# Output stores split over two DMA queues, per-slot load and store semaphores, and batched register loads of batch and expert indices

A Trainium2 kernel in raw Bass, reviewed for correctness before it was run.

## The reference

~~~python
import numpy as np
import jax
import jax.numpy as jnp
def _softmax(x, axis=-1):
    return jax.nn.softmax(x, axis=axis)
def _gelu(x):
    return jax.nn.gelu(x, approximate=True)
def _silu(x):
    return jax.nn.silu(x)
def _sigmoid(x):
    return jax.nn.sigmoid(x)
def _layernorm(x, axis=-1, eps=1e-05):
    m = jnp.mean(x, axis=axis, keepdims=True)
    v = jnp.var(x, axis=axis, keepdims=True)
    return (x - m) / jnp.sqrt(v + eps)
def _scatter_add(tgt, idx, src, axis=0):
    return tgt.at[idx].add(src)
def _segment_sum(src, seg, n):
    return jax.ops.segment_sum(src, seg, n)
kernel_name = 'mk_cond_seq_d1_seqx_r4_557c2a'
def setup_inputs(seed: int=0):
    np.random.seed(seed)
    _w = jnp.asarray
    def _rec_inputs():
        import jax
        import jax.numpy as jnp
        _rk = jax.random.key(seed)
        x = -1.528e-05 + 0.9999 * jax.random.normal(jax.random.fold_in(_rk, 1), (64, 64, 512), jnp.float32)
        _lenS = 64 - jax.random.randint(jax.random.fold_in(_rk, 7), (64,), 0, max(1, 64 // 4) + 1, jnp.int32)
        _lenS2 = 64 - jax.random.randint(jax.random.fold_in(_rk, 8), (64,), 0, max(1, 64 // 4) + 1, jnp.int32)
        itok_B_1_2 = jax.random.randint(jax.random.fold_in(_rk, 11), (64,), 1, 3, jnp.int32)
        return (x, itok_B_1_2)
    x, itok_B_1_2 = _rec_inputs()
    def _L0_cond_setup():
        import jax, jax.numpy as jnp
        import numpy as np
        B, S, H = (8, 512, 512)
        BN = 256
        E = 3
        LN_EPS = 1e-05
        key = jax.random.key(seed)
        ks = jax.random.split(key, 8)
        stream = jax.random.randint(ks[0], (B,), 0, E, dtype=jnp.int32)
        hidden_states = jax.random.normal(ks[1], (B, S, H), dtype=jnp.float32)
        W_down = jax.random.normal(ks[2], (E, H, BN), dtype=jnp.float32) * 0.02
        b_down = jnp.zeros((E, BN), dtype=jnp.float32)
        W_up = jax.random.normal(ks[3], (E, BN, H), dtype=jnp.float32) * 0.02
        b_up = jnp.zeros((E, H), dtype=jnp.float32)
        ln_w = jnp.ones((E, H), dtype=jnp.float32)
        ln_b = jnp.zeros((E, H), dtype=jnp.float32)
        return {'stream': stream, 'hidden_states': hidden_states, 'W_down': W_down, 'b_down': b_down, 'W_up': W_up, 'b_up': b_up, 'ln_w': ln_w, 'ln_b': ln_b}
    _L0_cond_all = _L0_cond_setup()
    _L0_cond_in = {k: v for k, v in _L0_cond_all.items() if k in ('W_down', 'b_down', 'W_up', 'b_up', 'ln_w', 'ln_b')}
    del _L0_cond_all
    return {'x': x, 'itok_B_1_2': itok_B_1_2, 'L0_cond_W_down': _L0_cond_in['W_down'], 'L0_cond_b_down': _L0_cond_in['b_down'], 'L0_cond_W_up': _L0_cond_in['W_up'], 'L0_cond_b_up': _L0_cond_in['b_up'], 'L0_cond_ln_w': _L0_cond_in['ln_w'], 'L0_cond_ln_b': _L0_cond_in['ln_b']}
def reference(x, itok_B_1_2, L0_cond_W_down, L0_cond_b_down, L0_cond_W_up, L0_cond_b_up, L0_cond_ln_w, L0_cond_ln_b):
    import jax
    import jax.numpy as jnp
    def _L0_cond_ref(stream, hidden_states, W_down, b_down, W_up, b_up, ln_w, ln_b):
        import jax, jax.numpy as jnp
        import numpy as np
        B, S, H = (8, 512, 512)
        BN = 256
        E = 3
        LN_EPS = 1e-05
        Wd = W_down[stream]
        bd = b_down[stream]
        Wu = W_up[stream]
        bu = b_up[stream]
        g = ln_w[stream]
        b = ln_b[stream]
        residual = hidden_states
        h = jnp.einsum('bsh,bhk->bsk', hidden_states, Wd) + bd[:, None, :]
        h = jax.nn.gelu(h, approximate=False)
        h = jnp.einsum('bsk,bkh->bsh', h, Wu) + bu[:, None, :]
        h = residual + h
        mean = jnp.mean(h, axis=-1, keepdims=True)
        var = jnp.mean(jnp.square(h - mean), axis=-1, keepdims=True)
        h = (h - mean) * jax.lax.rsqrt(var + LN_EPS)
        return h * g[:, None, :] + b[:, None, :]
    x = _L0_cond_ref(itok_B_1_2, x, L0_cond_W_down, L0_cond_b_down, L0_cond_W_up, L0_cond_b_up, L0_cond_ln_w, L0_cond_ln_b)
    return x
_drawn_inputs = setup_inputs
def setup_inputs(seed=0):
    import zlib
    import numpy as np
    out = dict(_drawn_inputs(seed))
    spreads = {'L0_cond_b_down': (0.0, 0.413),
     'L0_cond_b_up': (0.0, 0.1),
     'L0_cond_ln_w': (1.0, 0.2),
     'L0_cond_ln_b': (0.0, 0.1)}
    factors = {}
    for name, (base, spread) in spreads.items():
        noise = np.random.default_rng([zlib.crc32(name.encode()), seed]).standard_normal(out[name].shape)
        drawn = base * np.exp(spread * noise) if base else spread * noise
        out[name] = jnp.asarray(drawn.astype(out[name].dtype))
    for name, factor in factors.items():
        out[name] = (out[name] * factor).astype(out[name].dtype)
    return out
~~~

## The kernel before

This version passed the check below.

~~~python
from contextlib import ExitStack
import concourse.bass as bass
from concourse import mybir
F32 = mybir.dt.float32
F32R = mybir.dt.float32r
I32 = mybir.dt.int32
ALU = mybir.AluOpType
ACT = mybir.ActivationFunctionType
P = 128
LN_EPS = 1e-5
def adapter_program(nc, x, itok, w_down, b_down, w_up, b_up, ln_w, ln_b, out):
    B, S, H = x.shape
    E, _, BN = w_down.shape
    assert 2 * S == P and H % P == 0 and BN % P == 0 and B & (B - 1) == 0
    KH = H // P
    KB = BN // P
    TILES = (B + E - 1) // 2
    SLOTS = 2 * TILES
    CODE = E * B
    RANGE = 256
    assert CODE <= RANGE and RANGE * SLOTS < 2 ** 24
    assert TILES % 4 == 1 and TILES > 8
    DEEP = 4
    STORE_LAG = 5
    PAR = 2
    with ExitStack() as ctx:
        def sb(name, shape, dt=F32):
            return ctx.enter_context(nc.sbuf_tensor(name, shape, dt))
        def ps(name, shape, dt=F32):
            return ctx.enter_context(nc.psum_tensor(name, shape, dt))
        def sem(name):
            return ctx.enter_context(nc.semaphore(name))
        ident = sb("ident", [P, P])
        ones_r = sb("ones_r", [P, P], F32R)
        half_neg = sb("half_neg", [P, 1])
        before = sb("before", [B, B])
        slot_row = sb("slot_row", [B, SLOTS])
        batch_col = sb("batch_col", [B, 1])
        ones_col = sb("ones_col", [B, 1])
        is_row1 = sb("is_row1", [P, 1])
        sign_row = sb("sign_row", [P, 1])
        wd = sb("wd", [P, E, KH, BN])
        wd_hi = sb("wd_hi", [P, E * KH * BN], F32R)
        wd_lo = sb("wd_lo", [P, E * KH * BN], F32R)
        wu = sb("wu", [P, E, KB, H])
        wu_hi = sb("wu_hi", [P, E * KB * H], F32R)
        wu_lo = sb("wu_lo", [P, E * KB * H], F32R)
        bd = sb("bd", [2, E * BN])
        bd_hi = sb("bd_hi", [2, E * BN], F32R)
        bd_rest = sb("bd_rest", [2, E * BN])
        bd_parts = sb("bd_parts", [P, E * BN], F32R)
        bu_rows = sb("bu_rows", [P, E * H])
        lnw_rows = sb("lnw_rows", [P, E * H])
        lnb_rows = sb("lnb_rows", [P, E * H])
        itok_all_i = sb("itok_all_i", [B, B], I32)
        itok_own_i = sb("itok_own_i", [B, 1], I32)
        itok_all = sb("itok_all", [B, B])
        itok_own = sb("itok_own", [B, 1])
        sort_a = sb("sort_a", [B, B])
        sort_b = sb("sort_b", [B, E, B])
        rank = sb("rank", [B, 1])
        count = sb("count", [B, E])
        pairs_i = sb("pairs_i", [B, E], I32)
        even = sb("even", [B, E])
        ahead = sb("ahead", [B, E])
        pos = sb("pos", [B, 1])
        code_col = sb("code_col", [B, 1])
        key_col = sb("key_col", [B, 1])
        onehot = sb("onehot", [B, SLOTS])
        key_row = sb("key_row", [1, SLOTS])
        key_filled = sb("key_filled", [1, SLOTS], I32)
        slot_code = sb("slot_code", [1, 1 + SLOTS], I32)
        slot_batch = sb("slot_batch", [1, SLOTS], I32)
        tile_expert = sb("tile_expert", [1, TILES], I32)
        slot_code_f = sb("slot_code_f", [1, 1 + SLOTS])
        slot_same = sb("slot_same", [1, SLOTS])
        slot_batch_f = sb("slot_batch_f", [1, SLOTS])
        slot_store = sb("slot_store", [1, SLOTS], I32)
        xs = sb("xs", [P, DEEP, H])
        xb = sb("xb", [P, DEEP, H])
        xT_hi = sb("xT_hi", [P, PAR, KH * P], F32R)
        xT_lo = sb("xT_lo", [P, PAR, KH * P], F32R)
        g = sb("g", [P, PAR, BN])
        gT_hi = sb("gT_hi", [P, PAR, KB * P], F32R)
        gT_lo = sb("gT_lo", [P, PAR, KB * P], F32R)
        r = sb("r", [P, DEEP, H])
        r_sum = sb("r_sum", [P, DEEP])
        r_nmean = sb("r_nmean", [P, DEEP])
        sq_junk = sb("sq_junk", [P, H])
        sq_sum = sb("sq_sum", [P, DEEP])
        var_eps = sb("var_eps", [P, DEEP])
        rstd = sb("rstd", [P, DEEP])
        normed = sb("normed", [P, PAR, H])
        scaled = sb("scaled", [P, PAR, H])
        res = sb("res", [P, DEEP, H])
        xT_ps = [ps(f"xT_ps{i}", [P, KH * P]) for i in range(PAR)]
        h_ps = [ps(f"h_ps{i}", [P, 512]) for i in range(PAR)]
        gT_ps = [ps(f"gT_ps{i}", [P, 512]) for i in range(PAR)]
        y_ps = [ps(f"y_ps{i}", [P, H]) for i in range(PAR)]
        key_ps = gT_ps[1]
        itok_in = sem("itok_in")
        wd_in = sem("wd_in")
        wu_in = sem("wu_in")
        bd_in = sem("bd_in")
        bu_in = sem("bu_in")
        lnw_in = sem("lnw_in")
        lnb_in = sem("lnb_in")
        const_raw = sem("const_raw")
        const_ready = sem("const_ready")
        sorting = sem("sorting")
        key_ready = sem("key_ready")
        slots_ready = sem("slots_ready")
        w_hi_ready = sem("w_hi_ready")
        w_lo_ready = sem("w_lo_ready")
        bd_step = sem("bd_step")
        x_in = [sem(f"x_in{i}") for i in range(PAR)]
        xT_ready = sem("xT_ready")
        xhi_ready = sem("xhi_ready")
        xlo_ready = sem("xlo_ready")
        h_ready = sem("h_ready")
        g_ready = sem("g_ready")
        gT_ready = sem("gT_ready")
        ghi_ready = sem("ghi_ready")
        glo_ready = sem("glo_ready")
        y_ready = sem("y_ready")
        xb_ready = sem("xb_ready")
        r_ready = sem("r_ready")
        nmean_ready = sem("nmean_ready")
        sq_ready = sem("sq_ready")
        var_ready = sem("var_ready")
        rstd_ready = sem("rstd_ready")
        normed_ready = sem("normed_ready")
        scaled_ready = sem("scaled_ready")
        res_ready = sem("res_ready")
        stored = [sem(f"stored{i}") for i in range(PAR)]
        def ds(start, n):
            return bass.ds(start, n)
        def loaded(eng, table, at, most):
            return nc.values_load(table[0:1, ds(at, 1)], engines=[eng.engine], min_val=0, max_val=most,
                                  skip_runtime_bounds_check_because="the sort clamps the experts, and so all codes")
        def expert_of(eng, t):
            return loaded(eng, tile_expert, t, E - 1)
        def landed_count(t, c):
            return 32 * (t // PAR + 1) if isinstance(t, int) else t * (32 // PAR) + 32 - (32 // PAR) * (c % PAR)
        def tiles(eng, step, first, last, unroll):
            whole = (last + 1 - first) // unroll
            with eng.Fori(0, whole) as k:
                for c in range(unroll):
                    step(k * unroll + (first + c), (first + c) % unroll)
            for t in range(first + whole * unroll, last + 1):
                step(t, t % unroll)
        block = ctx.enter_context(nc.Block())
        @block.sync
        def _(sp):
            sp.dma_start(itok_all_i[:], itok.rearrange("(a b) -> a b", a=1).broadcast_to([B, B])).then_inc(itok_in, 16)
            sp.dma_start(itok_own_i[:], itok.rearrange("(b a) -> b a", a=1)).then_inc(itok_in, 16)
            sp.wait_ge(slots_ready, 2)
            def load(t, c):
                for half in range(2):
                    b = loaded(sp, slot_batch, 2 * t + half, B - 1)
                    sp.dma_start(xs[half * S:(half + 1) * S, c % DEEP, :],
                                 x[ds(b, 1), :, :].rearrange("a s h -> (a s) h")).then_inc(x_in[c % PAR], 16)
            for t in range(DEEP):
                if t >= PAR:
                    sp.wait_ge(x_in[t % PAR], landed_count(t - PAR, t))
                load(t, t)
            def body(t, c):
                sp.wait_ge(xT_ready, t - DEEP + 1)
                sp.wait_ge(xb_ready, t - DEEP + 1)
                sp.wait_ge(x_in[c % PAR], landed_count(t - PAR, c))
                load(t, c)
            tiles(sp, body, DEEP, TILES - 1, 4)
        @block.gpsimd
        def _(pool):
            pool.memset(ident[:], 0.0).then_inc(const_raw, 1)
            pool.memset(before[:], 0.0).then_inc(const_raw, 1)
            pool.memset(half_neg[:], -0.5).then_inc(const_ready, 1)
            pool.memset(ones_col[:], 1.0).then_inc(const_ready, 1)
            pool.iota(slot_row[:], pattern=[[1, SLOTS]], base=0, channel_multiplier=0,
                      allow_small_or_imprecise_dtypes=True).then_inc(const_ready, 1)
            pool.iota(batch_col[:], pattern=[[0, 1]], base=0, channel_multiplier=1,
                      allow_small_or_imprecise_dtypes=True).then_inc(const_ready, 1)
            pool.iota(is_row1[0:2, :], pattern=[[0, 1]], base=0, channel_multiplier=1,
                      allow_small_or_imprecise_dtypes=True).then_inc(const_ready, 1)
            pool.iota(sign_row[0:2, :], pattern=[[0, 1]], base=1, channel_multiplier=-2,
                      allow_small_or_imprecise_dtypes=True).then_inc(const_ready, 1)
            pool.wait_ge(const_raw, 2)
            pool.affine_select(out=before[:], in_=before[:], compare_op=ALU.is_ge, fill=1.0, base=0,
                               pattern=[[1, B]], channel_multiplier=-1).then_inc(const_ready, 1)
            pool.affine_select(out=ident[:], in_=ident[:], compare_op=ALU.not_equal, fill=1.0, base=0,
                               pattern=[[-1, P]], channel_multiplier=1).then_inc(const_ready, 1)
            pool.wait_ge(slots_ready, 2)
            def add_bias(t, c):
                e = expert_of(pool, t)
                pool.wait_ge(x_in[c % PAR], landed_count(t, c))
                if not isinstance(t, int) or t >= DEEP:
                    pool.wait_ge(r_ready, t - DEEP + 1)
                pool.tensor_tensor(xb[:, c % DEEP, :], xs[:, c % DEEP, :], bu_rows[:, ds(e * H, H)],
                                   ALU.add).then_inc(xb_ready, 1)
            def power(t, c):
                pool.wait_ge(var_ready, t + 1)
                pool.tensor_tensor(rstd[:, c % DEEP:c % DEEP + 1], var_eps[:, c % DEEP:c % DEEP + 1], half_neg[:],
                                   ALU.pow).then_inc(rstd_ready, 1)
            def scale(t, c):
                e = expert_of(pool, t)
                pool.wait_ge(normed_ready, t + 1)
                if not isinstance(t, int) or t >= PAR:
                    pool.wait_ge(res_ready, t - PAR + 1)
                pool.tensor_tensor(scaled[:, c % PAR, :], normed[:, c % PAR, :], lnw_rows[:, ds(e * H, H)],
                                   ALU.mult).then_inc(scaled_ready, 1)
            pool.wait_ge(bu_in, 16)
            for t in range(4):
                add_bias(t, t)
            pool.wait_ge(lnw_in, 16)
            def body(t, c):
                power(t, c)
                scale(t, c)
                add_bias(t + 4, c)
            body(0, 0)
            tiles(pool, body, 1, TILES - 5, 4)
            for t in range(TILES - 4, TILES):
                power(t, t)
                scale(t, t)
        @block.scalar
        def _(act):
            act.dma_start(wd[:], w_down.rearrange("e (c p) n -> p e c n", p=P)).then_inc(wd_in, 16)
            act.dma_start(bd[:], b_down.rearrange("(a e) n -> a (e n)", a=1).broadcast_to([2, E * BN])).then_inc(bd_in, 16)
            act.dma_start(wu[:], w_up.rearrange("e (c p) n -> p e c n", p=P)).then_inc(wu_in, 16)
            for rows, vec, landed in ((bu_rows, b_up, bu_in), (lnw_rows, ln_w, lnw_in), (lnb_rows, ln_b, lnb_in)):
                act.dma_start(rows[:], vec.rearrange("(a e) h -> a (e h)", a=1).broadcast_to([P, E * H])).then_inc(landed, 16)
            def store(t, c):
                act.wait_ge(res_ready, t + 1)
                if not isinstance(t, int) or t >= PAR:
                    act.wait_ge(stored[c % PAR], landed_count(t - PAR, c))
                for half in range(2):
                    b = nc.values_load(slot_store[0:1, ds(2 * t + half, 1)], engines=[act.engine], min_val=0, max_val=B - 1,
                                       skip_runtime_bounds_check_because="the DMA checks it: beyond B - 1 it skips")
                    act.dma_start(out[ds(b, 1), :, :].rearrange("a s h -> (a s) h"),
                                  res[half * S:(half + 1) * S, c % DEEP, :],
                                  bounds_check="skip_entire_dma").then_inc(stored[c % PAR], 16)
            def x_hi(t, c):
                act.wait_ge(xT_ready, t + 1)
                act.copy(xT_hi[:, c % PAR, :], xT_ps[c % PAR][:]).then_inc(xhi_ready, 1)
            def gelu(t, c):
                act.wait_ge(h_ready, t + 1)
                act.activation(g[:, c % PAR, :], h_ps[c % PAR][:, 0:BN], ACT.Gelu).then_inc(g_ready, 1)
            def g_hi(t, c):
                act.wait_ge(gT_ready, t + 1)
                act.copy(gT_hi[:, c % PAR, :], gT_ps[c % PAR][:, 0:BN]).then_inc(ghi_ready, 1)
            def square(t, c):
                act.wait_ge(nmean_ready, t + 1)
                if not isinstance(t, int) or t >= 1:
                    act.wait_ge(sq_ready, t)
                act.activation(sq_junk[:], r[:, c % DEEP, :], ACT.Square, bias=r_nmean[:, c % DEEP:c % DEEP + 1],
                               accum_out=sq_sum[:, c % DEEP:c % DEEP + 1]).then_inc(sq_ready, 1)
            act.wait_ge(wd_in, 16)
            for e in range(E):
                act.copy(wd_hi[:, e * KH * BN:(e + 1) * KH * BN],
                         wd[:, e, :, :].rearrange("p c n -> p (c n)")).then_inc(w_hi_ready, 1)
            x_hi(0, 0)
            x_hi(1, 1)
            act.wait_ge(wu_in, 16)
            for e in range(E):
                act.copy(wu_hi[:, e * KB * H:(e + 1) * KB * H],
                         wu[:, e, :, :].rearrange("p c n -> p (c n)")).then_inc(w_hi_ready, 1)
            gelu(0, 0)
            x_hi(2, 2)
            def body(t, c):
                g_hi(t - 1, c + 3)
                gelu(t, c)
                x_hi(t + 2, c + 2)
                if not (isinstance(t, int) and t < 2):
                    square(t - 2, c + 2)
                if not (isinstance(t, int) and t < STORE_LAG):
                    store(t - STORE_LAG, c + 4 * DEEP - STORE_LAG)
            act.wait_ge(slots_ready, 3)
            for t in range(1, STORE_LAG + 2):
                body(t, t)
            tiles(act, body, STORE_LAG + 2, TILES - 3, 4)
            for t in range(TILES - 2, TILES + STORE_LAG):
                if t - 1 < TILES:
                    g_hi(t - 1, t - 1)
                if t < TILES:
                    gelu(t, t)
                if t - 2 < TILES:
                    square(t - 2, t - 2)
                store(t - STORE_LAG, t - STORE_LAG)
            for i in range(PAR):
                act.wait_ge(stored[i], 32 * len(range(i, TILES, PAR)))
        @block.vector
        def _(dve):
            steps = [0]
            def link(ins):
                steps[0] += 1
                ins.then_inc(sorting, 1)
                dve.wait_ge(sorting, steps[0])
            dve.memset(slot_code[0:1, 0:1], CODE)
            dve.memset(bd_parts[:].bitcast(F32), 0.0).then_inc(bd_step, 1)
            dve.memset(ones_r[:].bitcast(F32), 1.0).then_inc(bd_step, 1)
            dve.wait_ge(const_ready, 8)
            dve.wait_ge(itok_in, 32)
            dve.tensor_scalar(itok_all[:], itok_all_i[:], 0.0, float(E - 1), ALU.max, ALU.min)
            link(dve.tensor_scalar(itok_own[:], itok_own_i[:], 0.0, float(E - 1), ALU.max, ALU.min))
            dve.scalar_tensor_tensor(out=sort_a[:], in0=itok_all[:], scalar=itok_own[:], in1=before[:],
                                     op0=ALU.is_equal, op1=ALU.mult, accum_out=rank[:])
            for e in range(E - 1):
                last = dve.tensor_scalar(sort_b[:, e, :], itok_all[:], float(e), None, ALU.is_equal, ALU.add,
                                         accum_out=count[:, e:e + 1])
            link(last)
            link(dve.tensor_scalar(pairs_i[:, 0:E - 1], count[:, 0:E - 1], 0.5, 0.25, ALU.mult, ALU.add))
            link(dve.tensor_scalar(even[:, 0:E - 1], pairs_i[:, 0:E - 1], 2.0, None, ALU.mult))
            for e in range(E - 1):
                last = dve.tensor_scalar(ahead[:, e:e + 1], itok_own[:], float(e + 1), even[:, e:e + 1],
                                         ALU.is_ge, ALU.mult)
            dve.tensor_scalar(code_col[:], itok_own[:], float(B), batch_col[:], ALU.mult, ALU.add)
            link(last)
            link(dve.tensor_scalar(pos[:], rank[:], ahead[:, 0:1], ahead[:, 1:2], ALU.add, ALU.add))
            dve.tensor_scalar(key_col[:], pos[:], float(RANGE), code_col[:], ALU.mult, ALU.add)
            dve.tensor_scalar(onehot[:], slot_row[:], pos[:], None, ALU.is_equal).then_inc(key_ready, 1)
            dve.wait_ge(key_ready, 2)
            link(dve.tensor_copy(key_row[:], key_ps[0:1, 0:SLOTS]))
            link(dve.tensor_tensor_scan(key_filled[:], key_row[:], key_row[:], 0.0, ALU.max, ALU.max))
            link(dve.tensor_scalar(slot_code[:, 1:1 + SLOTS], key_filled[:], RANGE - 1, None, ALU.bitwise_and))
            dve.tensor_copy(slot_code_f[:], slot_code[:])
            dve.tensor_scalar(tile_expert[:], slot_code[:, 1:1 + SLOTS:2], B.bit_length() - 1, None,
                              ALU.logical_shift_right).then_inc(slots_ready, 1)
            link(dve.tensor_scalar(slot_batch[:], slot_code[:, 1:1 + SLOTS], B - 1, None, ALU.bitwise_and))
            dve.tensor_copy(slot_batch_f[:], slot_batch[:]).then_inc(slots_ready, 1)
            link(dve.tensor_tensor(slot_same[:], slot_code_f[:, 1:1 + SLOTS], slot_code_f[:, 0:SLOTS], ALU.is_equal))
            dve.scalar_tensor_tensor(out=slot_store[:], in0=slot_same[:], scalar=float(B), in1=slot_batch_f[:],
                                     op0=ALU.mult, op1=ALU.add).then_inc(slots_ready, 1)
            dve.wait_ge(bd_in, 16)
            dve.tensor_copy(bd_hi[:], bd[:]).then_inc(bd_step, 1)
            dve.tensor_scalar(bd_rest[:], bd[:], is_row1[0:2, :], None, ALU.mult).then_inc(bd_step, 1)
            dve.wait_ge(bd_step, 4)
            dve.scalar_tensor_tensor(out=bd_parts[0:2, :], in0=bd_hi[:].bitcast(F32), scalar=sign_row[0:2, :],
                                     in1=bd_rest[:], op0=ALU.mult, op1=ALU.add).then_inc(bd_step, 1)
            for e in range(E):
                n = KH * BN
                dve.wait_ge(w_hi_ready, e + 1)
                dve.tensor_tensor(wd_lo[:, e * n:(e + 1) * n], wd[:, e, :, :].rearrange("p c n -> p (c n)"),
                                  wd_hi[:, e * n:(e + 1) * n].bitcast(F32), ALU.subtract).then_inc(w_lo_ready, 1)
            def x_lo(t, c):
                dve.wait_ge(xhi_ready, t + 1)
                dve.tensor_tensor(xT_lo[:, c % PAR, :], xT_ps[c % PAR][:], xT_hi[:, c % PAR, :].bitcast(F32),
                                  ALU.subtract).then_inc(xlo_ready, 1)
            def g_lo(t, c):
                dve.wait_ge(ghi_ready, t + 1)
                dve.tensor_tensor(gT_lo[:, c % PAR, :], gT_ps[c % PAR][:, 0:BN], gT_hi[:, c % PAR, :].bitcast(F32),
                                  ALU.subtract).then_inc(glo_ready, 1)
            def residual(t, c):
                dve.wait_ge(y_ready, t + 1)
                dve.wait_ge(xb_ready, t + 1)
                dve.scalar_tensor_tensor(out=r[:, c % DEEP, :], in0=y_ps[c % PAR][:], scalar=1.0, in1=xb[:, c % DEEP, :],
                                         op0=ALU.mult, op1=ALU.add,
                                         accum_out=r_sum[:, c % DEEP:c % DEEP + 1]).then_inc(r_ready, 1)
                dve.wait_ge(r_ready, t + 1)
                dve.tensor_scalar(r_nmean[:, c % DEEP:c % DEEP + 1], r_sum[:, c % DEEP:c % DEEP + 1], -1.0 / H, None,
                                  ALU.mult).then_inc(nmean_ready, 1)
            def variance(t, c):
                dve.wait_ge(sq_ready, t + 1)
                dve.tensor_scalar(var_eps[:, c % DEEP:c % DEEP + 1], sq_sum[:, c % DEEP:c % DEEP + 1], 1.0 / H, LN_EPS,
                                  ALU.mult, ALU.add).then_inc(var_ready, 1)
            def normalise(t, c):
                dve.wait_ge(rstd_ready, t + 1)
                if not isinstance(t, int) or t >= PAR:
                    dve.wait_ge(scaled_ready, t - PAR + 1)
                dve.tensor_scalar(normed[:, c % PAR, :], r[:, c % DEEP, :], r_nmean[:, c % DEEP:c % DEEP + 1],
                                  rstd[:, c % DEEP:c % DEEP + 1], ALU.add, ALU.mult).then_inc(normed_ready, 1)
            def shift(t, c):
                e = expert_of(dve, t)
                dve.wait_ge(scaled_ready, t + 1)
                if not isinstance(t, int) or t >= DEEP:
                    dve.wait_ge(stored[c % PAR], landed_count(t - DEEP, c))
                dve.tensor_tensor(res[:, c % DEEP, :], scaled[:, c % PAR, :], lnb_rows[:, ds(e * H, H)],
                                  ALU.add).then_inc(res_ready, 1)
            x_lo(0, 0)
            x_lo(1, 1)
            for e in range(E):
                n = KB * H
                dve.wait_ge(w_hi_ready, E + e + 1)
                dve.tensor_tensor(wu_lo[:, e * n:(e + 1) * n], wu[:, e, :, :].rearrange("p c n -> p (c n)"),
                                  wu_hi[:, e * n:(e + 1) * n].bitcast(F32), ALU.subtract).then_inc(w_lo_ready, 1)
            x_lo(2, 2)
            dve.wait_ge(lnb_in, 16)
            def body(t, c):
                first = t if isinstance(t, int) else 100
                g_lo(t - 1, c + 3)
                if first >= 3:
                    variance(t - 3, c + 1)
                if first >= 2:
                    residual(t - 2, c + 2)
                if first >= 3:
                    normalise(t - 3, c + 1)
                x_lo(t + 2, c + 2)
                if first >= 4:
                    shift(t - 4, c)
            for t in range(1, 9):
                body(t, t % 4)
            tiles(dve, body, 9, TILES - 3, 4)
            for t in range(TILES - 2, TILES + 4):
                if t <= TILES:
                    g_lo(t - 1, t - 1)
                if t - 3 < TILES:
                    variance(t - 3, t - 3)
                if t - 2 < TILES:
                    residual(t - 2, t - 2)
                if t - 3 < TILES:
                    normalise(t - 3, t - 3)
                if t - 4 < TILES:
                    shift(t - 4, t - 4)
        @block.tensor
        def _(pe):
            pe.wait_ge(key_ready, 1)
            pe.matmul(key_ps[0:1, 0:SLOTS], key_col[:], onehot[:], start=True, stop=True).then_inc(key_ready, 1)
            def transpose_x(t, c):
                pe.wait_ge(x_in[c % PAR], landed_count(t, c))
                for k in range(KH):
                    mm = pe.transpose(xT_ps[c % PAR][:, k * P:(k + 1) * P], xs[:, c % DEEP, k * P:(k + 1) * P], ident[:])
                mm.then_inc(xT_ready, 1)
            def down(t, c, e):
                w0 = e * (KH * BN)
                pe.wait_ge(xlo_ready, t + 1)
                h = h_ps[c % PAR][:, 0:BN]
                pe.matmul(h, ones_r[:], bd_parts[:, ds(e * BN, BN)], start=True, stop=False)
                for x_half, w_half in ((xT_hi, wd_hi), (xT_hi, wd_lo), (xT_lo, wd_hi)):
                    for k in range(KH):
                        mm = pe.matmul(h, x_half[:, c % PAR, k * P:(k + 1) * P], w_half[:, ds(w0 + k * BN, BN)],
                                       start=False, stop=(x_half is xT_lo and k == KH - 1))
                mm.then_inc(h_ready, 1)
            def transpose_g(t, c):
                pe.wait_ge(g_ready, t + 1)
                for k in range(KB):
                    mm = pe.transpose(gT_ps[c % PAR][:, k * P:(k + 1) * P], g[:, c % PAR, k * P:(k + 1) * P], ident[:])
                mm.then_inc(gT_ready, 1)
            def up(t, c, e):
                w0 = e * (KB * H)
                if not isinstance(t, int) or t >= PAR:
                    pe.wait_ge(r_ready, t - PAR + 1)
                pe.wait_ge(glo_ready, t + 1)
                for n, (g_half, w_half) in enumerate(((gT_hi, wu_hi), (gT_hi, wu_lo), (gT_lo, wu_hi))):
                    for k in range(KB):
                        mm = pe.matmul(y_ps[c % PAR][:], g_half[:, c % PAR, k * P:(k + 1) * P],
                                       w_half[:, ds(w0 + k * H, H)], start=(n == 0 and k == 0),
                                       stop=(n == 2 and k == KB - 1))
                mm.then_inc(y_ready, 1)
            pe.wait_ge(slots_ready, 2)
            transpose_x(0, 0)
            transpose_x(1, 1)
            pe.wait_ge(bd_step, 5)
            pe.wait_ge(w_lo_ready, E)
            down(0, 0, expert_of(pe, 0))
            transpose_x(2, 2)
            e0 = expert_of(pe, 0)
            e1 = expert_of(pe, 1)
            transpose_g(0, 0)
            down(1, 1, e1)
            transpose_x(3, 3)
            pe.wait_ge(w_lo_ready, 2 * E)
            up(0, 0, e0)
            def body(t, c):
                e_up = expert_of(pe, t)
                e_down = expert_of(pe, t + 1)
                transpose_g(t, c)
                down(t + 1, c + 1, e_down)
                if not isinstance(t, int) or t + 3 < TILES:
                    transpose_x(t + 3, c + 3)
                up(t, c, e_up)
            body(1, 1)
            tiles(pe, body, 2, TILES - 4, 4)
            body(TILES - 3, TILES - 3)
            body(TILES - 2, TILES - 2)
            e_up = expert_of(pe, TILES - 1)
            transpose_g(TILES - 1, TILES - 1)
            up(TILES - 1, TILES - 1, e_up)
_INS = ['x', 'itok_B_1_2', 'L0_cond_W_down', 'L0_cond_b_down', 'L0_cond_W_up', 'L0_cond_b_up', 'L0_cond_ln_w',
        'L0_cond_ln_b']
def kernel(**inputs):
    import numpy as _np
    import concourse.bacc as _bacc
    from concourse import mybir as _mybir
    from concourse.bass_utils import run_bass_kernel_spmd as _run
    nc = _bacc.Bacc("TRN2", target_bir_lowering=False, num_devices=1)
    arrays, args = {}, []
    for name in _INS:
        a = _np.ascontiguousarray(inputs[name])
        arrays[f"in_{name}_dram"] = a
        args.append(nc.dram_tensor(f"in_{name}_dram", a.shape, _mybir.dt.from_np(a.dtype), kind="ExternalInput").ap())
    shape = inputs['x'].shape
    args.append(nc.dram_tensor("out_dram", shape, _mybir.dt.float32, kind="ExternalOutput").ap())
    adapter_program(nc, *args)
    r = _run(nc, [arrays], core_ids=[0])
    return r.results[0]["out_dram"]
~~~

## The change

Each tile's output store is divided: SP writes the lower 64 partitions nine tiles behind its loads, and ACT writes the upper 64 partitions five tiles behind. `x_in` and `stored` become one semaphore per buffer slot, so the extra waits that kept two tiles from sharing a semaphore can be dropped. A packed `io_table` gives SP two load batches and one store batch in one register load, and PE fetches two experts at once. The aim is less sequencer time on ACT, SP and PE.

~~~diff
--- before.py
+++ after.py
@@ -20,8 +20,9 @@
     RANGE = 256
     assert CODE <= RANGE and RANGE * SLOTS < 2 ** 24
     assert TILES % 4 == 1 and TILES > 8
     DEEP = 4
+    STORE_A_LAG = 9
     STORE_LAG = 5
     PAR = 2
     with ExitStack() as ctx:
         def sb(name, shape, dt=F32):
@@ -70,8 +71,9 @@
         key_row = sb("key_row", [1, SLOTS])
         key_filled = sb("key_filled", [1, SLOTS], I32)
         slot_code = sb("slot_code", [1, 1 + SLOTS], I32)
         slot_batch = sb("slot_batch", [1, SLOTS], I32)
+        io_table = sb("io_table", [1, 3 * (TILES + STORE_A_LAG)], I32)
         tile_expert = sb("tile_expert", [1, TILES], I32)
         slot_code_f = sb("slot_code_f", [1, 1 + SLOTS])
         slot_same = sb("slot_same", [1, SLOTS])
         slot_batch_f = sb("slot_batch_f", [1, SLOTS])
@@ -112,9 +114,9 @@
         slots_ready = sem("slots_ready")
         w_hi_ready = sem("w_hi_ready")
         w_lo_ready = sem("w_lo_ready")
         bd_step = sem("bd_step")
-        x_in = [sem(f"x_in{i}") for i in range(PAR)]
+        x_in = [sem(f"x_in{i}") for i in range(DEEP)]
         xT_ready = sem("xT_ready")
         xhi_ready = sem("xhi_ready")
         xlo_ready = sem("xlo_ready")
         h_ready = sem("h_ready")
@@ -131,18 +133,18 @@
         rstd_ready = sem("rstd_ready")
         normed_ready = sem("normed_ready")
         scaled_ready = sem("scaled_ready")
         res_ready = sem("res_ready")
-        stored = [sem(f"stored{i}") for i in range(PAR)]
+        stored = [sem(f"stored{i}") for i in range(DEEP)]
         def ds(start, n):
             return bass.ds(start, n)
         def loaded(eng, table, at, most):
             return nc.values_load(table[0:1, ds(at, 1)], engines=[eng.engine], min_val=0, max_val=most,
                                   skip_runtime_bounds_check_because="the sort clamps the experts, and so all codes")
         def expert_of(eng, t):
             return loaded(eng, tile_expert, t, E - 1)
         def landed_count(t, c):
-            return 32 * (t // PAR + 1) if isinstance(t, int) else t * (32 // PAR) + 32 - (32 // PAR) * (c % PAR)
+            return 32 * (t // DEEP + 1) if isinstance(t, int) else t * (32 // DEEP) + 32 - (32 // DEEP) * (c % DEEP)
         def tiles(eng, step, first, last, unroll):
             whole = (last + 1 - first) // unroll
             with eng.Fori(0, whole) as k:
                 for c in range(unroll):
@@ -154,23 +156,35 @@
         def _(sp):
             sp.dma_start(itok_all_i[:], itok.rearrange("(a b) -> a b", a=1).broadcast_to([B, B])).then_inc(itok_in, 16)
             sp.dma_start(itok_own_i[:], itok.rearrange("(b a) -> b a", a=1)).then_inc(itok_in, 16)
             sp.wait_ge(slots_ready, 2)
-            def load(t, c):
+            io_regs = [sp.alloc_register(f"io{i}") for i in range(3)]
+            def entries(t, n):
+                sp.reg_load(io_regs[:n], io_table[0:1, ds(3 * t, n)])
+                return [sp.snap(reg, min_val=0, max_val=B - 1) for reg in io_regs[:n]]
+            def load(t, c, batches):
+                if not isinstance(t, int) or t >= DEEP:
+                    sp.wait_ge(xT_ready, t - DEEP + 1)
+                    sp.wait_ge(xb_ready, t - DEEP + 1)
                 for half in range(2):
-                    b = loaded(sp, slot_batch, 2 * t + half, B - 1)
                     sp.dma_start(xs[half * S:(half + 1) * S, c % DEEP, :],
-                                 x[ds(b, 1), :, :].rearrange("a s h -> (a s) h")).then_inc(x_in[c % PAR], 16)
-            for t in range(DEEP):
-                if t >= PAR:
-                    sp.wait_ge(x_in[t % PAR], landed_count(t - PAR, t))
-                load(t, t)
+                                 x[ds(batches[half], 1), :, :].rearrange("a s h -> (a s) h")).then_inc(x_in[c % DEEP], 16)
+            def store(t, c, batch):
+                sp.wait_ge(res_ready, t + 1)
+                sp.dma_start(out[ds(batch, 1), :, :].rearrange("a s h -> (a s) h"), res[0:S, c % DEEP, :],
+                             bounds_check="skip_entire_dma").then_inc(stored[c % DEEP], 16)
+            for t in range(STORE_A_LAG):
+                load(t, t, entries(t, 2))
+            sp.wait_ge(slots_ready, 3)
             def body(t, c):
-                sp.wait_ge(xT_ready, t - DEEP + 1)
-                sp.wait_ge(xb_ready, t - DEEP + 1)
-                sp.wait_ge(x_in[c % PAR], landed_count(t - PAR, c))
-                load(t, c)
-            tiles(sp, body, DEEP, TILES - 1, 4)
+                batch_a, batch_b, out_a = entries(t, 3)
+                load(t, c, (batch_a, batch_b))
+                store(t - STORE_A_LAG, c + 4 * DEEP - STORE_A_LAG, out_a)
+            tiles(sp, body, STORE_A_LAG, TILES - 1, 4)
+            for t in range(TILES - STORE_A_LAG, TILES):
+                store(t, t, entries(t + STORE_A_LAG, 3)[2])
+            for i in range(DEEP):
+                sp.wait_ge(stored[i], 32 * len(range(i, TILES, DEEP)))
         @block.gpsimd
         def _(pool):
             pool.memset(ident[:], 0.0).then_inc(const_raw, 1)
             pool.memset(before[:], 0.0).then_inc(const_raw, 1)
@@ -191,9 +205,9 @@
                                pattern=[[-1, P]], channel_multiplier=1).then_inc(const_ready, 1)
             pool.wait_ge(slots_ready, 2)
             def add_bias(t, c):
                 e = expert_of(pool, t)
-                pool.wait_ge(x_in[c % PAR], landed_count(t, c))
+                pool.wait_ge(x_in[c % DEEP], landed_count(t, c))
                 if not isinstance(t, int) or t >= DEEP:
                     pool.wait_ge(r_ready, t - DEEP + 1)
                 pool.tensor_tensor(xb[:, c % DEEP, :], xs[:, c % DEEP, :], bu_rows[:, ds(e * H, H)],
                                    ALU.add).then_inc(xb_ready, 1)
@@ -228,17 +242,13 @@
             act.dma_start(wu[:], w_up.rearrange("e (c p) n -> p e c n", p=P)).then_inc(wu_in, 16)
             for rows, vec, landed in ((bu_rows, b_up, bu_in), (lnw_rows, ln_w, lnw_in), (lnb_rows, ln_b, lnb_in)):
                 act.dma_start(rows[:], vec.rearrange("(a e) h -> a (e h)", a=1).broadcast_to([P, E * H])).then_inc(landed, 16)
             def store(t, c):
+                batch = nc.values_load(slot_store[0:1, ds(2 * t + 1, 1)], engines=[act.engine], min_val=0, max_val=B - 1,
+                                       skip_runtime_bounds_check_because="the DMA checks it: beyond B - 1 it skips")
                 act.wait_ge(res_ready, t + 1)
-                if not isinstance(t, int) or t >= PAR:
-                    act.wait_ge(stored[c % PAR], landed_count(t - PAR, c))
-                for half in range(2):
-                    b = nc.values_load(slot_store[0:1, ds(2 * t + half, 1)], engines=[act.engine], min_val=0, max_val=B - 1,
-                                       skip_runtime_bounds_check_because="the DMA checks it: beyond B - 1 it skips")
-                    act.dma_start(out[ds(b, 1), :, :].rearrange("a s h -> (a s) h"),
-                                  res[half * S:(half + 1) * S, c % DEEP, :],
-                                  bounds_check="skip_entire_dma").then_inc(stored[c % PAR], 16)
+                act.dma_start(out[ds(batch, 1), :, :].rearrange("a s h -> (a s) h"), res[S:P, c % DEEP, :],
+                              bounds_check="skip_entire_dma").then_inc(stored[c % DEEP], 16)
             def x_hi(t, c):
                 act.wait_ge(xT_ready, t + 1)
                 act.copy(xT_hi[:, c % PAR, :], xT_ps[c % PAR][:]).then_inc(xhi_ready, 1)
             def gelu(t, c):
@@ -266,14 +276,14 @@
             gelu(0, 0)
             x_hi(2, 2)
             def body(t, c):
                 g_hi(t - 1, c + 3)
+                if not isinstance(t, int) or t >= STORE_LAG:
+                    store(t - STORE_LAG, c + 4 * DEEP - STORE_LAG)
                 gelu(t, c)
                 x_hi(t + 2, c + 2)
-                if not (isinstance(t, int) and t < 2):
+                if not isinstance(t, int) or t >= 2:
                     square(t - 2, c + 2)
-                if not (isinstance(t, int) and t < STORE_LAG):
-                    store(t - STORE_LAG, c + 4 * DEEP - STORE_LAG)
             act.wait_ge(slots_ready, 3)
             for t in range(1, STORE_LAG + 2):
                 body(t, t)
             tiles(act, body, STORE_LAG + 2, TILES - 3, 4)
@@ -284,10 +294,8 @@
                     gelu(t, t)
                 if t - 2 < TILES:
                     square(t - 2, t - 2)
                 store(t - STORE_LAG, t - STORE_LAG)
-            for i in range(PAR):
-                act.wait_ge(stored[i], 32 * len(range(i, TILES, PAR)))
         @block.vector
         def _(dve):
             steps = [0]
             def link(ins):
@@ -324,12 +332,16 @@
             dve.tensor_copy(slot_code_f[:], slot_code[:])
             dve.tensor_scalar(tile_expert[:], slot_code[:, 1:1 + SLOTS:2], B.bit_length() - 1, None,
                               ALU.logical_shift_right).then_inc(slots_ready, 1)
             link(dve.tensor_scalar(slot_batch[:], slot_code[:, 1:1 + SLOTS], B - 1, None, ALU.bitwise_and))
-            dve.tensor_copy(slot_batch_f[:], slot_batch[:]).then_inc(slots_ready, 1)
+            dve.tensor_copy(slot_batch_f[:], slot_batch[:])
+            io_view = io_table[:].rearrange("p (t n) -> p t n", n=3)
+            dve.tensor_copy(io_view[:, 0:TILES, 0:2],
+                            slot_batch[:].rearrange("p (t n) -> p t n", n=2)).then_inc(slots_ready, 1)
             link(dve.tensor_tensor(slot_same[:], slot_code_f[:, 1:1 + SLOTS], slot_code_f[:, 0:SLOTS], ALU.is_equal))
-            dve.scalar_tensor_tensor(out=slot_store[:], in0=slot_same[:], scalar=float(B), in1=slot_batch_f[:],
-                                     op0=ALU.mult, op1=ALU.add).then_inc(slots_ready, 1)
+            link(dve.scalar_tensor_tensor(out=slot_store[:], in0=slot_same[:], scalar=float(B), in1=slot_batch_f[:],
+                                     op0=ALU.mult, op1=ALU.add))
+            dve.tensor_copy(io_view[:, STORE_A_LAG:, 2], slot_store[:, 0:SLOTS:2]).then_inc(slots_ready, 1)
             dve.wait_ge(bd_in, 16)
             dve.tensor_copy(bd_hi[:], bd[:]).then_inc(bd_step, 1)
             dve.tensor_scalar(bd_rest[:], bd[:], is_row1[0:2, :], None, ALU.mult).then_inc(bd_step, 1)
             dve.wait_ge(bd_step, 4)
@@ -370,9 +382,9 @@
             def shift(t, c):
                 e = expert_of(dve, t)
                 dve.wait_ge(scaled_ready, t + 1)
                 if not isinstance(t, int) or t >= DEEP:
-                    dve.wait_ge(stored[c % PAR], landed_count(t - DEEP, c))
+                    dve.wait_ge(stored[c % DEEP], landed_count(t - DEEP, c))
                 dve.tensor_tensor(res[:, c % DEEP, :], scaled[:, c % PAR, :], lnb_rows[:, ds(e * H, H)],
                                   ALU.add).then_inc(res_ready, 1)
             x_lo(0, 0)
             x_lo(1, 1)
@@ -412,10 +424,14 @@
         @block.tensor
         def _(pe):
             pe.wait_ge(key_ready, 1)
             pe.matmul(key_ps[0:1, 0:SLOTS], key_col[:], onehot[:], start=True, stop=True).then_inc(key_ready, 1)
+            expert_regs = [pe.alloc_register(f"expert{i}") for i in range(2)]
+            def experts_from(t):
+                pe.reg_load(expert_regs, tile_expert[0:1, ds(t, 2)])
+                return [pe.snap(reg, min_val=0, max_val=E - 1) for reg in expert_regs]
             def transpose_x(t, c):
-                pe.wait_ge(x_in[c % PAR], landed_count(t, c))
+                pe.wait_ge(x_in[c % DEEP], landed_count(t, c))
                 for k in range(KH):
                     mm = pe.transpose(xT_ps[c % PAR][:, k * P:(k + 1) * P], xs[:, c % DEEP, k * P:(k + 1) * P], ident[:])
                 mm.then_inc(xT_ready, 1)
             def down(t, c, e):
@@ -450,18 +466,16 @@
             pe.wait_ge(bd_step, 5)
             pe.wait_ge(w_lo_ready, E)
             down(0, 0, expert_of(pe, 0))
             transpose_x(2, 2)
-            e0 = expert_of(pe, 0)
-            e1 = expert_of(pe, 1)
+            e0, e1 = experts_from(0)
             transpose_g(0, 0)
             down(1, 1, e1)
             transpose_x(3, 3)
             pe.wait_ge(w_lo_ready, 2 * E)
             up(0, 0, e0)
             def body(t, c):
-                e_up = expert_of(pe, t)
-                e_down = expert_of(pe, t + 1)
+                e_up, e_down = experts_from(t)
                 transpose_g(t, c)
                 down(t + 1, c + 1, e_down)
                 if not isinstance(t, int) or t + 3 < TILES:
                     transpose_x(t + 3, c + 3)
~~~

## The check

The check is the build for the chip, then a run in the instruction-level simulator with its race detector on. The run must end, and the outputs must be finite and agree with the reference within bounds. The ways it can end:

A. it passes
B. a data race: two accesses to the same memory (SBUF, PSUM or DRAM) that nothing orders, a PSUM bank conflict among them
C. a semaphore race: a wait that different increments can meet, or an increment or clear that is not ordered with a wait and can change what the wait sees
D. deadlock or hang: instructions wait on each other for ever, whether the build finds the cycle, the simulator stops, or the run times out
E. NaN or inf turns up in an output or on the way
F. wrong values: finite, but they differ from the reference by more than the check allows
G. a read of memory that was never written or still holds another tile's data, or an access out of bounds
H. the build refuses the kernel: no space, an operand or instruction that the hardware rules do not allow, or a check of the builder such as low-precision accumulation
I. the chip stops the program with an error

## The review, before the run

Sizes: B=64, S=64, E=3, so TILES=33, SLOTS=66, and `io_table` is [1,126] int32, viewed as 42 rows of 3.

**Least trusted place: the tail of SP.** `store(t, t, entries(t + STORE_A_LAG, 3)[2])` runs for t=24..32 and loads rows 33..41 in full.
- Column 2 of those rows is written by `io_view[:, STORE_A_LAG:, 2]`, which covers rows 9..41.
- Columns 0 and 1 are written only for rows 0..32, so 18 words reach registers without ever being written.
- Only element `[2]` is used, so no address depends on them. The words are int32, so the simulator's NaN fill appears as an odd integer.
- This fails only if the register load itself tests for unwritten bytes, or if `snap(..., max_val=B - 1)` checks at run time. The value 64, which marks a skipped store, can pass through the same snap, so the code treats the limits as a declaration.

**Other table reads.**
- The static loads read `entries(t, 2)` for t=0..8, elements 0..25, after `slots_ready` 2. DVE's later column-2 write starts at element 29, so the two are disjoint.
- The loop reads rows 9..32 after `sp.wait_ge(slots_ready, 3)`, and all three columns are written by then.
- `link` on `slot_store` orders it before the final copy, which posts increment 3. ACT also waits for 3.
- SP's `out_a` in row t is `slot_store[2(t-9)]`, matching `store(t - STORE_A_LAG, ...)` and `res[0:S]`. ACT uses `2 * t + 1` with `res[S:P]`.
- `experts_from(31)` reads entries 31 and 32 of 33, which is in bounds.

**landed_count.** The dynamic form 8t+32-8(c%4) needs c≡t mod 4, where parity used to suffice.
- SP store: c+7 against t-9. ACT store: c+11 against t-5. Pool: `add_bias(t + 4, c)`. PE: `transpose_x(t + 3, c + 3)`. DVE: `shift(t - 4, c)`. All agree.
- Loop coverage: SP 9..32 (6×4), ACT 7..30 (6×4), Pool 1..28 (7×4), PE 2..29 (7×4), DVE 9..28 plus 29 and 30.

**x_in.** Load t waits for `xT_ready` and `xb_ready` at t-3. PE and Pool have then both consumed tile t-4 in that slot and passed its semaphore wait. Tiles 0..3 use four separate semaphores. Dropping SP's own wait is sound, and `xs` reuse is ordered as before.

**stored.** SP and ACT add 16 each per tile.
- `shift(t)` waits for every increment through tile t-4. Neither engine can issue tile t's store until `res_ready` reaches t+1, which follows that wait. No later increment can stand in for an earlier one, and `res` is not overwritten while being read.
- SP's final waits are 288 for slot 0 and 256 for the others, covering ACT's halves too.
- A skipped DMA must still increment, as it already had to before.

**Deadlock.**
- DVE body T needs `x_lo(T+2)`. SP load T+2 follows SP store T-8, which needs `shift(T-8)` from DVE body T-4.
- `shift(T-4)` needs both stores of T-8. SP issues its half after load T+1, whose needs are `transpose_x(T-3)` and `add_bias(T-3)`. ACT issues its half in body T-3. All of these come earlier.
- ACT now stores t-5 before `gelu(t)`. It needs `shift(t-5)` in DVE body t-1, whose latest needs are `x_hi(t+1)` and `square(t-4)`, both from earlier ACT bodies.
- Start: load 8 needs `add_bias(4)`, hence `normalise(0)` in DVE body 3, which needs no tile past 4. `shift(4)` needs SP store 0, which follows load 9 and `add_bias(5)`; those do not need `shift(4)`.
- End: `shift(28)` waits for store 24, the first of SP's tail.

**Output.** Repeated slots carry 64 and are skipped, so each batch is written once and concurrent stores from two queues touch different rows.

**Build.** The shapes [1,33,2] and [1,33] match. SBUF grows by 504 bytes and four semaphores are added. Multi-register `reg_load` and `snap` limits are API use that the previous version did not exercise. Every load is snapped before its registers are reloaded.

**Numerics.** The arithmetic is unchanged, and the copied indices are at most 64, exact in fp32.

Chances: A 0.66, B 0.03, C 0.04, D 0.04, E 0.01, F 0.02, G 0.13, H 0.05, I 0.02.

Forecast: A.

## The result

The version read memory that it had not written, or went out of bounds.

~~~text
RuntimeError: Attempt to read data for sbuf tensor io_table (id: 47) accessed memory that's partially uninitialized
~~~

## The repair

A later version passed the same check. Against the failing version:

~~~diff
--- before.py
+++ after.py
@@ -158,8 +158,8 @@
             sp.dma_start(itok_own_i[:], itok.rearrange("(b a) -> b a", a=1)).then_inc(itok_in, 16)
             sp.wait_ge(slots_ready, 2)
             io_regs = [sp.alloc_register(f"io{i}") for i in range(3)]
-            def entries(t, n):
-                sp.reg_load(io_regs[:n], io_table[0:1, ds(3 * t, n)])
+            def entries(t, first, n):
+                sp.reg_load(io_regs[:n], io_table[0:1, ds(3 * t + first, n)])
                 return [sp.snap(reg, min_val=0, max_val=B - 1) for reg in io_regs[:n]]
             def load(t, c, batches):
                 if not isinstance(t, int) or t >= DEEP:
@@ -173,15 +173,15 @@
                 sp.dma_start(out[ds(batch, 1), :, :].rearrange("a s h -> (a s) h"), res[0:S, c % DEEP, :],
                              bounds_check="skip_entire_dma").then_inc(stored[c % DEEP], 16)
             for t in range(STORE_A_LAG):
-                load(t, t, entries(t, 2))
+                load(t, t, entries(t, 0, 2))
             sp.wait_ge(slots_ready, 3)
             def body(t, c):
-                batch_a, batch_b, out_a = entries(t, 3)
+                batch_a, batch_b, out_a = entries(t, 0, 3)
                 load(t, c, (batch_a, batch_b))
                 store(t - STORE_A_LAG, c + 4 * DEEP - STORE_A_LAG, out_a)
             tiles(sp, body, STORE_A_LAG, TILES - 1, 4)
             for t in range(TILES - STORE_A_LAG, TILES):
-                store(t, t, entries(t + STORE_A_LAG, 3)[2])
+                store(t, t, *entries(t + STORE_A_LAG, 2, 1))
             for i in range(DEEP):
                 sp.wait_ge(stored[i], 32 * len(range(i, TILES, DEEP)))
         @block.gpsimd
~~~

## Why

The fault is a register load on SP that covers more words than DVE ever wrote. The tail of the SP stream holds it:

`store(t, t, entries(t + STORE_A_LAG, 3)[2])`

**What is written.** With B = 64 and E = 3, TILES is 33 and SLOTS is 66. `io_table` is therefore [1, 126], or 42 rows of three words. Two DVE copies fill it.

- `io_view[:, 0:TILES, 0:2]` writes columns 0 and 1 of rows 0 to 32, which is 66 words.
- `io_view[:, STORE_A_LAG:, 2]` writes column 2 of rows 9 to 41, which is 33 words.

That makes 99 of 126 words. The other 27 are column 2 of rows 0 to 8 and columns 0 and 1 of rows 33 to 41. Nothing else writes the table.

**What is read.**

- The static loads call `entries(t, 2)` for rows 0 to 8. They read columns 0 and 1 only, and both are written.
- The loop calls `entries(t, 3)` for rows 9 to 32. All three columns are written there.
- The tail runs for t = 24 to 32 and so loads rows 33 to 41. Each load asks for three words, of which only the third is written.

The first tail trip, t = 24, reads elements 99 to 101. Elements 99 and 100 were never written and 101 was. A load with some words written and some not fits the message, which names `io_table` as "partially uninitialized". The `[2]` is applied to the Python list after the instruction has been emitted. It selects a value but does not narrow the load, because `sp.reg_load(io_regs[:n], io_table[0:1, ds(3 * t, n)])` has already asked for n words.

Missing order does not explain the failure. The tail follows `sp.wait_ge(slots_ready, 3)`, and both copies precede that third increment. The words are missing because no instruction produces them.

**The repair.** `entries(t, first, n)` gains an offset inside the row, used in `ds(3 * t + first, n)`. The line that removes the fault is `store(t, t, *entries(t + STORE_A_LAG, 2, 1))`. It reads element 3·(t + 9) + 2 alone, so t = 24 reads element 101. The star unpacks the one-element list into the `batch` argument.

The calls `entries(t, 0, 2)` and `entries(t, 0, 3)` only follow the new signature and read the same elements as before. The tail is thus the only place whose accesses changed, and the later version passed. This confirms the tail as the source.

It is a cure, since the unwritten words are no longer read. It does not hide them by filling them. A memset of the table before the two copies would probably also have met the check, at the price of an extra instruction that must be ordered before those copies (not run).

**What the evidence does not settle.** The message gives neither a row nor an instruction, so t = 24 comes from SP's program order. It also does not show whether the simulator keeps a map of written bytes or recognises its fill value.

## On a chip

By the code, no wrong output should follow on a chip: the two extra words of each tail load would be whatever SBUF held, and only element `[2]` reaches an address. This rests on the code alone; nothing shown says whether a register load or `snap` with limits would object to such a value on the chip.

## The review in hindsight

The review found the place and the cause, then chose A with 0.66 against 0.13 for G. It wrote that "18 words reach registers without ever being written", which is the fault, with the right rows and columns.

The sentence "Only element `[2]` is used, so no address depends on them" is true of the code. The step that went wrong was to take it as a reason for a pass, together with "The words are int32, so the simulator's NaN fill appears as an odd integer." The review took the harm to depend on how the value is used and assumed that int32 data would hide the fill. The check objects to the read itself, whatever becomes of the value. The review named that condition, "only if the register load itself tests for unwritten bytes", but closed it with no line of code. The three-word load from rows with one written word, counted in the review itself, is by the list of endings "a read of memory that was never written", and that pointed to G.

One smaller slip had no part in the failure. `slot_store` is `slot_same` times 64 plus the batch, so a skipped slot carries 64 to 127, not 64.

## What to carry to other kernels

When several small loads are merged into one wide load from a packed table, compare the words written with the words each load covers, at the first and last rows as well as in the steady loop. Columns that are shifted against each other by a pipeline lag leave holes at both ends of the table. Picking one result out of a list does not narrow the load that filled the list, and this simulator stopped at a read of unwritten int32 words although their values were thrown away.
